# A change to a kernel

A Trainium2 kernel in raw Bass. Each change is traced through the code before it is run; then its result is given, and at the end why.

## The inputs

From the reference program:

~~~python
kernel_name = 'mk_gnn_preln_d4_gnn_r16_0a44e4'
~~~

The reference program's inputs, by name, type and shape:

~~~text
x: float32 [6250, 128]
src: int32 [200000]
dst: int32 [200000]
edge_type_8: int32 [200000]
edge_weight1: float32 [200000, 1]
L0_gnn_W: float32 [128, 256]
L0_gnn_b: float32 [128]
L1_gnn_W1: float32 [128, 128]
L1_gnn_b1: float32 [128]
L1_gnn_W2: float32 [128, 1]
L1_gnn_b2: float32 [1]
L1_gnn_W4: float32 [128, 128]
L1_gnn_b4: float32 [128]
L2_gnn_Wp: float32 [128, 128]
L2_gnn_bp: float32 [128]
L2_gnn_Wl: float32 [128, 128]
L2_gnn_bl: float32 [128]
L2_gnn_Wr: float32 [128, 128]
L3_gnn_weight: float32 [8, 128, 128]
L3_gnn_loop_weight: float32 [128, 128]
~~~

## The kernel

This version passes the check below. Parts that the changes do not touch are left out, as marked.

~~~python
import concourse.bass as bass
from concourse import mybir
from concourse.alu_op_type import AluOpType as ALU
from contextlib import ExitStack
import itertools
ACT = mybir.ActivationFunctionType
AXX = mybir.AxisListType.X
F32, I32, U32, BF16 = mybir.dt.float32, mybir.dt.int32, mybir.dt.uint32, mybir.dt.bfloat16
P = 128
TPG = 4
WIN = 64
CH = 4
NSLOT = 10
HP_SLOT = 7
HP_FIRST = 5
H3_SLOT = 5
NONE = 4
NONE_F = 3
PACK = 2
PACK_SHARE = 1168 / 1563
FIRST_SHARE = 880 / 1563
BUNDLE = 128
PACKS3 = ((4, 36), (2, 76), (1, 148))
WIN3, SLOTS3, NQ3 = 2, 16, 3
HEAD_END, HEAD_WIN, HEAD_SPAN, HEAD_BATCH = 66, 16, 11, 4
SPAN = 108
MARGIN = 64
H3 = 3 * 128 + 4
MULTIPLY_STEP = 7
KEYS3_TURNS = {3: "keys3_rows", 6: "keys3_spread", 9: "keys3_keys", 13: "keys3_total", 15: "keys3_outside"}
EARLY = 2
# ... lines 32 to 37 stand in the diff
        self.handle, self.value = handle, 0
    def up(self, by=1):
        self.value += by
        return self.value
def gnn_program(nc, ins, out):
    x_in = ins["x"]
    n_nodes, d = x_in.shape
    n_edges = ins["src"].shape[0]
    n_rel = ins["L3_gnn_weight"].shape[0]
    assert d == P
    nb = -(-n_nodes // P)
    npad = nb * P
    nt = -(-n_edges // P)
    ng = -(-nt // TPG)
    nr = -(-nt // P)
    npt = int(PACK_SHARE * nt + 1e-6) // TPG * TPG
    npg = npt // TPG
    npk = npt // PACK
    needed = [-(-(39 * (k + 1) * PACK * P + 4 * n_edges) // (2 * n_edges)) for k in range(npk)]
    bundles = []
# ... lines 58 to 62 left out
    bundle_width = [len(members) * w for members, w in zip(bundles, bundle_w)]
    col_at = [sum(bundle_width[:u]) for u in range(len(bundles))]
# ... lines 65 to 81 left out
    g_bundles = []
# ... lines 83 to 89 left out
    chunks = [(c, min(CH, nb - c)) for c in range(0, nb, CH)]
# ... lines 91 to 96 left out
    g_sections = [(v, v + sum(1 for k in itertools.takewhile(lambda k: k == g_keys[v], g_keys[v:])), *g_keys[v])
                  for v in range(len(g_keys)) if v == 0 or g_keys[v - 1] != g_keys[v]]
    chunk_at = [next((u for u, members in enumerate(bundles) if n_nodes * (members[0] * PACK) ** 2 >= ((c + m) * P + MARGIN) * nt * nt), None)
                if (c + m) * P <= floors[g_bundle_of[npg]] else None for c, m in chunks]
    ceiling = min(npad, -(-(n_nodes * npt * npt // (nt * nt) + MARGIN) // (CH * P)) * CH * P)
# ... lines 102 to 104 left out
    sections = [(u, u + sum(1 for f in itertools.takewhile(lambda f: f == forms[u], forms[u:])), *forms[u]) for u in range(len(forms))
                if u == 0 or forms[u - 1] != forms[u]]
# ... lines 107 to 114 left out
    with ExitStack() as ctx:
        def sb(name, shape, dt=F32):
            return ctx.enter_context(nc.sbuf_tensor(name, shape, dt))
        def sem(name):
            return Sem(ctx.enter_context(nc.semaphore(name)))
# ... lines 120 to 128 left out
        rblk = nr * P
        x = sb("x", [P, nb, P])
        h = sb("h", [P, nb, P])
        counts = h[:, :, :].rearrange("p b f -> p (b f)").bitcast(BF16).rearrange("p (s q w) -> p s q w", s=2, w=BUNDLE)
        acc = sb("acc", [P, 2, npad])
        rself = acc[:, 1, :].rearrange("p (b f) -> p b f", f=P)
        scratch = acc[:, :, :].rearrange("p k n -> p (k n)")
        hp_words = TPG * (2 * P + 1)
        spare = sb("rows", [P, HP_FIRST * hp_words])
        assert NSLOT * TPG * P <= HP_FIRST * hp_words
        rows = spare[:, 0:NSLOT * TPG * P].rearrange("p (a b c) -> p a b c", b=TPG, c=P)
# ... lines 140 to 147 left out
        dst_rel = sb("dst_rel", [P, rblk])
        win_node = sb("win_node", [P, ng])
        base_bint = sb("base_bint", [1, len(bundles) + len(g_bundles)], I32)
        col_node = sb("col_node", [P, len(bundles)])
# ... lines 152 to 190 left out
        at = NSR * P // 2 + n_late
# ... lines 192 to 215 left out
        base_row = oneh_words[0:1, 0:ng]
        onehb = oneh_words[:, 0:NONE * TPG * P // 2].bitcast(BF16).rearrange("p (s t w) -> p s t w", s=NONE, w=P)
        onesb = sb("onesb", [P, P], BF16)
# ... lines 219 to 229 left out
        ident = sb("ident", [P, P])
        ones = sb("ones", [P, P])
        iota_b = sb("iota_b", [P, P])
        iota_p = sb("iota_p", [P, 1])
# ... lines 234 to 241 left out
        bias0, bias1, bias4, biasp, biasl, w2 = (sb(n, [P, P]) for n in ("bias0", "bias1", "bias4", "biasp", "biasl", "w2"))
        n_inside = sb("n_inside", [P, 1])
        outside = sb("outside", [1, 1], I32)
# ... lines 245 to 247 left out
        ps = [ctx.enter_context(nc.psum_tensor(f"ps{i}", [P, 512], F32)) for i in range(8)]
        ps_t = ps[0:2]
# ... lines 250 to 254 left out
        s_wgt = sem("s_wgt")
        s_xin = [sem(f"s_xin{i}") for i in range(len(chunks))]
        s_pad = sem("s_pad")
        s_prep = sem("s_prep")
        s_prepT = sem("s_prepT")
        s_dstf = sem("s_dstf")
        s_ln = sem("s_ln")
        s_std = sem("s_std")
        s_h = sem("s_h")
        s_tr = sem("s_tr")
        s_hT = sem("s_hT")
        s_mm = sem("s_mm")
        s_node = sem("s_node")
        s_relu = sem("s_relu")
        s_tab = [sem(f"s_tab{i}") for i in range(3)]
        s_tabh = sem("s_tabh")
        s_zero = sem("s_zero")
# ... lines 272 to 312 left out
        s_hsum = sem("s_hsum")
# ... lines 314 to 319 stand in the diff
        s_park = sem("s_park")
# ... lines 321 to 324 left out
        gen_sems = [{k: ctx.enter_context(nc.semaphore(f"g{layer}_{k}")) for k in
# ... lines 326 to 343 left out
        turned = ((w0[:, 0:P], w0a), (w0[:, P:2 * P], w0b), (wp[:, :], wpT), (wl[:, :], wlT), (wr[:, :], wrT))
        edge_maps = ((f_dst, dst_rel), (f_src, idx_src), (f_rel, turned_rel), (raw_wt, turned_wt))
        n_const = s_const.up(8)
        n_pad = s_pad.up(2 + len(pads))
        n_win = s_win.up(16 * len(edge_ins) * (3 if rest_edges else 2))
# ... lines 349 to 355 stand in the diff
        stage2_at = [stage2[:, 0, :, :], stage2[:, 1, :, :], stage2_early]
        def bcast(v, m):
            return v[:, :].unsqueeze(1).to_broadcast([P, m, P])
        def rows_of(tab, c, m):
            return tab[c * P:(c + m) * P, :].rearrange("(b p) f -> p b f", p=P)
        plan = []
        bank_free, bank_held = {}, set()
        turn_at = {"bank": 0, "first": 0, "of": 6}
        x_now, x_read = {}, {}
        h_tr, h_read, h_pack, sums_read = {}, {}, {"n": 0}, {}
        h_at, hT_at = {}, {}
# ... lines 367 to 379 left out
        def give_bank(k, sem, n):
            bank_held.remove(k)
            bank_free[k] = (sem, n)
        def node_up(count=1):
            return s_node.up(count)
        def x_up(c, count=1):
            x_now[c] = s_node.up(count)
            return x_now[c]
        def plan_turn(c, m, slot):
            tr, hT = s_tr.up(), s_hT.up()
# ... lines 390 to 394 left out
        def plan_self_mm(layer, c, m, slot):
            k, free = take_bank()
            mm = s_mm.up()
            hT_free[slot] = mm
            plan.append(("self_mm", dict(layer=layer, c=c, m=m, slot=slot, hT=hT_at[c], bank=k, free=free, mm=mm)))
            return k, mm
# ... lines 401 to 409 stand in the diff
                give_bank(k, s_node, st["first"])
                tmp_free[i % 4] = (s_node, x_up(c))
# ... lines 412 to 417 left out
        def plan_split(layer, c, m, ready):
            slot = n_split["n"] % 2
            n_split["n"] += 1
            st = dict(layer=layer, c=c, m=m, slot=slot, ready=ready, free=split_free.get(slot, 0))
            st["hi"], st["sub"], st["mid"], st["sub2"], st["lo"] = s_part.up(), s_sub.up(), s_part.up(), s_sub.up(), s_lo.up()
            split_free[slot] = st["lo"]
            s_tabh.up(16)
            for part in ("split_hi", "split_mid", "split_lo"):
                plan.append((part, st))
                yield
        split_ready = {}
# ... lines 429 to 437 left out
        def plan_pre(layer, i, c, m, early=False):
# ... lines 439 to 441 left out
            plan.append(("ln_h", dict(layer=layer, i=i, c=c, m=m, nmr=n_nmr[c], x=x_now.get(c, 0), tr=h_tr.get(c, 0),
                                      read=h_read.get(c, 0), pack=h_pack["n"], store=list(h_kept), h=h_at[c])))
            x_read[c] = h_at[c]
            del n_nmr[c]
# ... lines 446 to 451 stand in the diff
            if layer == 1:
                k, free = take_bank()
                mm = s_mm.up()
                plan.append(("p_mm", dict(c=c, m=m, slot=slot, hT=hT_at[c], bank=k, free=free, mm=mm)))
                yield
                r = s_relu.up()
                plan.append(("p_out", dict(c=c, m=m, slot=slot, bank=k, mm=mm, stage=stage_free.get(slot, 0), relu=r,
                                           node=node_up())))
                give_bank(k, s_relu, r)
                stage_free[slot] = s_tab[slot].up(16 * 2)
            elif layer == 2:
                k, free = take_bank()
                mm = s_mm.up()
# ... lines 465 to 474 left out
            elif layer == 3:
                for j in range(m):
# ... lines 477 to 485 left out
                    plan.append(("rel", dict(b=c + j, j=j, slot=slot, sl=sl, hT=hT_at[c], bank=(k0, k1), free=(free0, free1),
                                             mm=(mm0, mm1), stage=rel_free.get(sl, 0), relu=r, node=nd)))
                    rel_free[sl] = s_tab[sl].up(16)
            if layer == 3:
                hT_free[slot] = s_mm.value
            else:
# ... lines 492 to 500 stand in the diff
                yield
                k, mm = plan_self_mm(3, c, m, i % 2)
                yield
                plan_self_add(3, i, c, m, k, mm)
# ... lines 505 to 565 left out
        def plan_chunk(layer, i, c, m, added=0, gen=0, early=False):
# ... lines 567 to 576 left out
        def interleave(chains):
            for _ in rounds(chains):
                pass
        def plan_edges_in():
            plan.append(("edges_f32", dict(last=s_prep.up(4))))
            n_flt = s_prep.value
            yield
            for v in range(len(edge_maps)):
                for b0 in range(0, nr, CH):
                    k, free = take_bank()
                    turned_at, copied = s_prepT.up(), s_prep.up()
                    plan.append(("edges_turn", dict(v=v, b0=b0, m=min(CH, nr - b0), bank=k, free=free, flt=n_flt,
                                                    turned=turned_at, copied=copied)))
# ... lines 590 to 605 stand in the diff
        def plan_heads(rel):
            slot_free.clear()
            n_copy, n_put, tails = {}, {}, []
            plan.append(("heads_begin", dict(tabh=s_tabh.value, node=s_node.value)))
            def scatter(g, one, row):
                e = head_of[g]
                first, last = g == heads[e][0], g == heads[e][-1]
# ... lines 613 to 616 left out
                if last:
                    k, at = e // HEAD_BATCH, e % HEAD_BATCH
# ... lines 619 to 654 left out
        def plan_edges(layer):
# ... lines 656 to 871 left out
            plan.append(("edges_begin", dict(layer=layer, tabh=s_tabh.value, tab=[s.value for s in s_tab], node=s_node.value,
# ... lines 873 to 886 stand in the diff
                steps = ((1, expand), (4, scatter), (2, hidden), (2, gates), (0, gather), (0, fetch_window), (3, onehot),
# ... lines 888 to 908 left out
            for turn in range(turns):
# ... lines 910 to 914 left out
                for waiting, n_ready in ((by_group, first_bundle + len(n_gadd)), (by_pack, len(n_added))):
                    if free and waiting and len(running) < (0, 1, 2, 2)[layer] and n_ready >= waiting[0][0]:
                        _, i, c, m = waiting.pop(0)
                        if layer == 2:
                            running.append(plan_post(2, i, c, m, s_add.value, s_gen.value))
                        else:
                            running.append(plan_chunk(layer, i, c, m, s_add.value, s_gen.value, early=True))
                        taken.add(c)
# ... lines 923 to 928 stand in the diff
                    credit += per_turn
# ... lines 930 to 959 left out
        for layer in range(4):
# ... lines 961 to 1205 left out
        def gpsimd_program(pool):
            pool.memset(ident[:, :], 0.0).then_inc(s_const.handle, 1)
            pool.memset(ones[:, :], 1.0).then_inc(s_const.handle, 1)
            pool.memset(onesb[:, :], 1.0).then_inc(s_const.handle, 1)
# ... lines 1210 to 1212 left out
            pool.iota(iota_p[:, :], [[1, 1]], base=0, channel_multiplier=1,
                      allow_small_or_imprecise_dtypes=True).then_inc(s_const.handle, 1)
            pool.iota(iota_k[:, :], [[1, n_key]], base=0, channel_multiplier=0).then_inc(s_const.handle, 1)
            pool.wait_ge(s_const.handle, n_const - 1)
# ... lines 1217 to 1223 stand in the diff
                    for k in range(3):
                        if st["tab"][k]:
                            pool.wait_ge(s_tab[k].handle, st["tab"][k])
                    if st["layer"] == 2:
                        pool.wait_ge(s_lo.handle, st["lo"])
# ... lines 1229 to 1254 left out
                elif kind == "iota_late":
                    pool.wait_ge(s_node.handle, st["node"])
                    pool.iota(iota_late, [[1, n_key]], base=0, channel_multiplier=0).then_inc(s_iota_late.handle, 1)
                elif kind == "late":
                    pool.wait_ge(s_pack.handle, st["pack"])
                    pool.iota(iota3, [[1, nb * w3]], base=0, channel_multiplier=0,
# ... lines 1261 to 1267 stand in the diff
                    if st["cnt"]:
                        pool.wait_ge(s_cnt.handle, st["cnt"])
                    pool.memset(acc[:, 0:2, c * P:(c + m) * P], 0.0).then_inc(s_zero.handle, 1)
# ... lines 1271 to 1276 left out
        def scalar_program(act):
            for t, a in weight_ins:
                act.dma_start(t[:, :], a).then_inc(s_wgt.handle, 16)
# ... lines 1280 to 1289 stand in the diff
                    act.activation(std[:, c:c + m], mv[:, c:c + m, 1], ACT.Sqrt, bias=eps_ln[:, 0:1]
                                   ).then_inc(s_std.handle, 1)
                elif kind == "ln_h":
# ... lines 1293 to 1296 left out
                    if st["x"]:
                        act.wait_ge(s_node.handle, max(st["x"], st["read"]))
# ... lines 1299 to 1344 left out
                elif kind == "edges_begin":
                    act.wait_ge(s_mm.handle, st["mm"])
                    if st["layer"] in (1, 2):
                        act.wait_ge(s_node.handle, st["node"])
                        act.wait_ge(s_relu.handle, st["relu"])
# ... lines 1350 to 1356 stand in the diff
                    for k in range(2):
                        act.wait_ge(s_cst[k].handle, st["store"][k])
                elif kind in ("split_hi", "split_mid", "split_lo"):
                    c, m = st["c"], st["m"]
                    rest = (rest0 if st["layer"] == 0 else rest2)[:, st["slot"], 0:m, :]
                    if kind == "split_hi":
                        act.wait_ge((s_h if st["layer"] == 0 else s_relu).handle, st["ready"])
# ... lines 1364 to 1439 left out
        def vector_program(dve):
            dve.memset(x[:, nb - 1, :], 0.0).then_inc(s_pad.handle, 1)
            dve.memset(h3[:, :, 3 * P:H3], 1.0).then_inc(s_pad.handle, 1)
# ... lines 1443 to 1454 stand in the diff
                    dve.tensor_copy(f_dst, raw_dst).then_inc(s_prep.handle, 1)
                    dve.tensor_copy(f_rel, raw_typ).then_inc(s_prep.handle, 1)
                    dve.wait_ge(s_prep.handle, n - 1)
                    dve.scalar_tensor_tensor(out=f_rel, in0=f_src, scalar=float(n_rel), in1=f_rel,
                                             op0=ALU.mult, op1=ALU.add).then_inc(s_prep.handle, 1)
                elif kind == "edges_turn":
                    b0, m = st["b0"], st["m"]
# ... lines 1462 to 1467 stand in the diff
                    c, m = st["c"], st["m"]
# ... lines 1469 to 1549 left out
                elif kind == "edges_begin" and st["layer"] in (1, 2):
                    dve.wait_ge(s_node.handle, st["node"])
                    dve.wait_ge(s_relu.handle, st["relu"])
                    if st["layer"] == 1:
                        dve.wait_ge(s_tabh.handle, st["tabh"])
# ... lines 1555 to 1557 left out
                elif kind == "iota_late":
                    dve.tensor_scalar(idx_late, idx_src[:, npt0:npt], P - 1, None, ALU.bitwise_and)
# ... lines 1560 to 1570 stand in the diff
                    c, m = st["c"], st["m"]
                    rest = (rest0 if st["layer"] == 0 else rest2)[:, st["slot"], 0:m, :]
                    if kind == "split_hi":
                        if st["free"]:
                            dve.wait_ge(s_lo.handle, st["free"])
                        dve.wait_ge(s_part.handle, st["hi"])
                        dve.tensor_tensor(out=rest, in0=h[:, c:c + m, :], in1=h3[:, c:c + m, 0:P], op=ALU.subtract
                                          ).then_inc(s_sub.handle, 1)
# ... lines 1579 to 1738 left out
                elif kind == "general":
                    layer, sums, g0 = st["layer"], st["sums"], st["g0"]
                    dve.wait_ge(s_add.handle, st["add"])
                    flag = outside_flag(dve, layer)
                    with dve.If(flag):
# ... lines 1744 to 1746 left out
                        if g0:
                            general_vector(dve, layer, sums, 0, g0, True)
                        general_vector(dve, layer, sums, g0, ng, False)
                    if layer == 1:
                        for v in rows_hp:
# ... lines 1752 to 1816 stand in the diff
            for u0, u1, n_p, w, floor in sections:
                a, b = bundles[u0][0], bundles[u0][0] + (u1 - u0) * n_p
                dve.memset(wvec[:, a * PACK:b * PACK], float(w)).then_inc(s_prep.handle, 1)
            n += 2 + len(sections)
# ... lines 1821 to 1840 stand in the diff
            n += 5
            dve.wait_ge(s_prep.handle, n)
            dve.tensor_tensor(out=f_in, in0=f_in, in1=u_blk.bitcast(F32), op=ALU.mult).then_inc(s_prep.handle, 1)
            dve.scalar_tensor_tensor(out=key[:, :], in0=f_blk, scalar=1.0, in1=key[:, :], op0=ALU.add, op1=ALU.add
                                     ).then_inc(s_prep.handle, 1)
            dve.wait_ge(s_prep.handle, n + 2)
            dve.tensor_tensor(out=key[:, :], in0=key[:, :], in1=f_in, op=ALU.mult).then_inc(s_prep.handle, 1)
            dve.tensor_scalar(gi, gd, 0.0, None, ALU.is_ge).then_inc(s_prep.handle, 1)
            dve.wait_ge(s_prep.handle, n + 4)
            dve.tensor_scalar(key[:, :], key[:, :], 1.0, None, ALU.subtract).then_inc(s_prep.handle, 1)
            n += 5
            assert n == st["prep"]
            dve.scalar_tensor_tensor(out=gi, in0=gd, scalar=float(P), in1=gi, op0=ALU.is_lt, op1=ALU.mult
                                     ).then_inc(s_prep.handle, 1)
            dve.wait_ge(s_prep.handle, n + 1)
# ... lines 1856 to 1862 stand in the diff
            at = 9 * nt3
            return tmp_words[0:1, at:at + nt3], tmp_words[0:1, at + nt3:at + nt3 + len(bundles3) * SLOTS3]
        def heads_row():
            at = 10 * nt3 + len(bundles3) * SLOTS3 + nth - nt3
# ... lines 1867 to 1869 left out
        def vector_keys3_rows(dve):
            first_row, first_col = rows3()
            n_packs = len(packs3)
            at = 8 * nt3
            absolute = tmp_words[0:1, at:at + nt3]
            pack_abs, pack_off, pack_far = (tmp_words[0:1, k * nt3:k * nt3 + n_packs] for k in (4, 5, 6))
            base = tmp_words[0:1, 7 * nt3:7 * nt3 + len(bundles3)]
# ... lines 1877 to 1922 left out
        def vector_keys3_keys(dve, st):
# ... lines 1924 to 1969 left out
            dve.tensor_scalar(key3[:, nt3:nth], head_key, 1.0, None, ALU.subtract).then_inc(s_key3.handle, 1)
            dve.drain().then_inc(s_key3.handle, 1)
        def vector_self_add(dve, st):
            layer, i, c, m = st["layer"], st["i"], st["c"], st["m"]
            xc = x[:, c:c + m, :]
# ... lines 1975 to 1984 stand in the diff
                    dve.wait_ge(st["tmp"][0].handle, st["tmp"][1])
                dve.tensor_tensor(out=tmp[:, tk, 0:m, :], in0=v, in1=bcast(bias4, m), op=ALU.add).then_inc(s_node.handle, 1)
                dve.wait_ge(s_node.handle, st["first"])
                dve.wait_ge(s_h.handle, st["read"])
# ... lines 1989 to 2000 left out
        def vector_post(dve, st):
# ... lines 2002 to 2021 left out
            elif layer == 2:
# ... lines 2023 to 2028 left out
                dve.wait_ge(s_node.handle, st["first"])
# ... lines 2030 to 2033 left out
                dve.memset(acc[:, 0, c * P:(c + m) * P], 0.0).then_inc(s_zero.handle, 1)
            else:
# ... lines 2036 to 2051 stand in the diff
                        pe.wait_ge(st["free"][0].handle, st["free"][1])
                    for j in range(m):
# ... lines 2054 to 2073 stand in the diff
                    pe.wait_ge(s_h.handle, st["h"])
                    if st["pst"]:
                        pe.wait_ge(s_hT.handle, st["pst"])
# ... lines 2077 to 2280 left out
                        general_tensor(pe, st["layer"], st["sums"])
# ... lines 2282 to 2306 left out
~~~

## The check

Each version is built for the chip and then run in the instruction-level simulator with its race detector on. The run must end, and the outputs must be finite and agree with the reference within bounds. A version can fail by a data race, a semaphore race, a deadlock, NaN or inf, wrong values, a read of memory that it has not written, or a refusal by the build. The simulator fills memory that was never written with NaN and refuses most reads of bytes that still belong to an earlier tile. The race detector takes semaphore waits and drains, with what follows from them, as order. Queue order serves between TensorE's matmuls and transposes, except in the row-tile case below; on another engine it does not order a compute instruction's write after an earlier compute instruction's read, whatever the distance. It also counts as data races, when nothing orders them, two engines on one PSUM bank and 32-partition quadrant, reads included; two matmuls from different row tiles of one tiling mode into one bank and quadrant; and two Pool instructions in which different Q7 cores both read or both write the same 16 partitions, the cores being counted from each operand's start partition. A wait on an engine's compute instruction covers its earlier compute instructions. Most reads of SBUF or PSUM bytes last written under another tensor's name are refused, padding included.

## Change 1, to the kernel above

~~~diff
--- before.py
+++ after.py
@@ -32,6 +32,7 @@
 NQS = 3
 NSR = 4
 N_PREP = 17
+WEIGHTS_ROUND, EDGES_ROUND = 4, 6
 EPS_LN, EPS_NORM = 1e-5, 1e-12
 class Sem:
     def __init__(self, handle):
@@ -314,6 +315,8 @@
         s_hrel = sem("s_hrel")
         s_idxh = sem("s_idxh")
         s_clean = sem("s_clean")
+        s_rows = sem("s_rows")
+        s_bias0 = sem("s_bias0")
         s_part = sem("s_part")
         s_sub = sem("s_sub")
         s_lo = sem("s_lo")
@@ -349,7 +352,7 @@
         n_wgt = s_wgt.up(16 * (len(weight_ins) + len(row_ins)))
         for i, (c, m) in enumerate(chunks):
             s_xin[i].up(16 * ((1 if c + m < nb or m > 1 else 0) + (1 if c + m == nb else 0)))
-        n_turned = [(s_prepT.up(), s_prep.up()) for _ in turned]
+        n_turned = []
         tiles = [min(TPG, nt - g * TPG) for g in range(ng)]
         node_banks = ps[2:8]
         hT_at_slot = [hT[:, 0, :], hT[:, 1, :], hT_early]
@@ -401,9 +404,8 @@
         def plan_self_add(layer, i, c, m, k, mm):
             st = dict(layer=layer, i=i, c=c, m=m, bank=k, mm=mm, x=x_now.get(c, 0), read=x_read.get(c, 0))
             if layer == 0:
-                st["first"] = x_up(c)
-                give_bank(k, s_node, st["first"])
-                x_up(c)
+                st["bias"] = s_bias0.value
+                give_bank(k, s_node, x_up(c))
             elif layer == 1:
                 st["tmp"] = tmp_free.get(i % 4)
                 st["first"] = node_up()
@@ -446,6 +448,9 @@
             if layer in (1, 3):
                 s_tabh.up(16)
             yield
+            if layer == 0:
+                plan.append(("add_bias0", dict(c=c, m=m, h=h_at[c], done=s_bias0.up())))
+                yield from plan_split(layer, c, m, h_at[c])
             slot = EARLY if early else next(turn_slots) % 2
             plan_turn(c, m, slot)
             yield
@@ -492,9 +497,9 @@
                 k, mm = plan_self_mm(layer, c, m, slot)
                 yield
                 plan_self_add(layer, i, c, m, k, mm)
-                if layer != 1 and not early:
+                if layer == 2 and not early:
                     yield
-                    yield from plan_split(layer, c, m, h_at[c] if layer == 0 else split_ready[c])
+                    yield from plan_split(layer, c, m, split_ready[c])
         def plan_late_self():
             for i, (c, m) in enumerate(chunks):
                 plan_turn(c, m, i % 2)
@@ -590,16 +595,36 @@
                     give_bank(k, s_prep, copied)
                     yield
         n_dstf = s_dstf.up(16)
-        interleave([plan_edges_in()] + [plan_pre(0, i, c, m) for i, (c, m) in enumerate(chunks)])
-        plan.append(("park", dict(turned=s_prep.value, done=s_park.up(16 * 2))))
-        win = dict(start=s_prep.value, lo=s_lo.value, tr=s_hT.value, node=s_node.value)
-        win["base"] = s_prep.up(4 + 4 * len(sections) + 2 * len(g_sections))
-        win["bcast"] = s_prepT.up()
-        win["prep"] = s_prep.up(N_PREP + len(sections))
+        turn_at["first"], turn_at["of"] = 0, 3
+        win = {}
+        def plan_setup():
+            for _ in range(WEIGHTS_ROUND):
+                yield
+            plan.append(("weights", dict()))
+            n_turned.extend((s_prepT.up(), s_prep.up()) for _ in turned)
+            for _ in range(EDGES_ROUND - WEIGHTS_ROUND):
+                yield
+            for k, _ in enumerate(plan_edges_in()):
+                if k == -(-nr // CH):
+                    win["dst"] = s_prep.value
+                    plan.append(("rows", win))
+                yield
+            plan.append(("park", dict(turned=s_prep.value, done=s_park.up(16 * 2))))
+            win["start"], win["rows"], win["bcast"] = s_prep.value, s_rows.up(4 + 4 * len(sections) + 2 * len(g_sections)), s_prepT.up()
+            yield
+            plan.append(("spread", win))
+            yield
+            win["base"] = s_prep.value
+            plan.append(("sources", win))
+            win["src"] = s_prep.up(4 + len(sections))
+            win["prep"] = s_prep.up(N_PREP - 4)
+        interleave([plan_setup()] + [plan_pre(0, i, c, m) for i, (c, m) in enumerate(chunks)])
+        win["lo"] = s_lo.value
         win["inside"] = s_prep.up(2)
         win["total"] = s_prepT.up()
         win["all"] = s_prep.up()
         plan.append(("windows", win))
+        turn_at["first"], turn_at["of"] = 0, 6
         slot_free = {slot: (s_park, s_park.value) for slot in range(H3_SLOT)}
         taken = set()
         n_scat_head = {}
@@ -873,14 +898,16 @@
                                              relu=s_relu.value, hT=s_hT.value, mm=s_mm.value, h=s_h.value, sub=s_sub.value,
                                              lo=s_lo.value)))
             if layer == 0:
-                for g in range(g0, min(g0 + 2, ng)):
+                for g in range(g0, min(g0 + H3_SLOT, ng)):
                     gather(g)
                 plan.append(("clear", dict(all=win["all"])))
-                s_zero.up()
+                s_zero.up(2)
+                n_cleared = s_zero.value
             if layer == 3:
                 for g in range(g0, g0 + 3):
                     gather(g)
-            plan.append(("cleared", dict(zero=s_zero.value)))
+            if layer:
+                plan.append(("cleared", dict(zero=s_zero.value)))
             if layer:
                 plan_general(layer, sums, g0)
             if layer == 1:
@@ -923,6 +950,8 @@
                 running[:] = [chain for chain in running if next(chain, "end") != "end"]
                 if layer == 1 and turn == NONE:
                     plan.append(("iota_late", dict(node=s_node.value, iota=s_iota_late.up())))
+                if layer == 0 and turn == 1:
+                    plan.append(("cleared", dict(zero=n_cleared)))
                 if layer == 2 and turn in KEYS3_TURNS:
                     plan.append((KEYS3_TURNS[turn], keys3))
                 if layer != 1 or turn > NONE:
@@ -1217,7 +1246,16 @@
             pool.affine_select(out=ident[:, :], in_=ident[:, :], compare_op=ALU.not_equal, fill=1.0,
                                base=0, pattern=[[-1, P]], channel_multiplier=1).then_inc(s_const.handle, 1)
             for kind, st in plan:
-                if kind == "windows":
+                if kind == "add_bias0":
+                    c, m = st["c"], st["m"]
+                    pool.wait_ge(s_h.handle, st["h"])
+                    if c == 0:
+                        pool.wait_ge(s_wgt.handle, n_wgt)
+                    pool.tensor_tensor(out=x[:, c:c + m, :], in0=x[:, c:c + m, :], in1=bcast(bias0, m), op=ALU.add
+                                       ).then_inc(s_bias0.handle, 1)
+                elif kind == "rows":
+                    gpsimd_rows(pool, st)
+                elif kind == "windows":
                     pool.wait_ge(s_prep.handle, st["start"])
                 elif kind == "edges_begin":
                     pool.wait_ge(s_tabh.handle, st["tabh"])
@@ -1261,7 +1299,7 @@
                               allow_small_or_imprecise_dtypes=True).then_inc(s_iota3.handle, 1)
                 elif kind == "clear":
                     pool.wait_ge(s_prep.handle, st["all"])
-                    pool.memset(acc[:, :, :], 0.0).then_inc(s_zero.handle, 1)
+                    pool.memset(acc[:, 0, :], 0.0).then_inc(s_zero.handle, 1)
                 elif kind == "post_mm" and st["layer"] == 0:
                     c, m = st["c"], st["m"]
                     pool.wait_ge(s_mm.handle, st["mm"])
@@ -1280,10 +1318,21 @@
             for t, a in row_ins:
                 act.dma_start(t[:, :], a.partition_broadcast(P)).then_inc(s_wgt.handle, 16)
             act.wait_ge(s_const.handle, n_const)
-            act.wait_ge(s_wgt.handle, n_wgt)
             for kind, st in plan:
-                if kind == "windows":
+                if kind == "weights":
+                    act.wait_ge(s_wgt.handle, n_wgt)
+                elif kind == "edges_begin" and st["layer"] == 0:
+                    act.wait_ge(s_mm.handle, st["mm"])
+                    act.wait_ge(s_tabh.handle, st["tabh"])
+                    act.wait_ge(s_sub.handle, st["sub"])
+                    n_col = BUNDLE - min(bundle_width)
+                    for k in range(2):
+                        act.activation(counts[:, k, :, BUNDLE - n_col:BUNDLE], iota_b[:, 0:n_col].unsqueeze(1).to_broadcast([P, nb, n_col]),
+                                       ACT.Relu, scale=0.0).then_inc(s_clean.handle, 1)
+                elif kind == "clear":
                     act.wait_ge(s_prep.handle, st["all"])
+                    act.activation(acc[:, 1, :].rearrange("p (b f) -> p b f", f=P), iota_b[:, :].unsqueeze(1).to_broadcast([P, nb, P]),
+                                   ACT.Relu, scale=0.0).then_inc(s_zero.handle, 1)
                 elif kind == "ln_stats":
                     c, m = st["c"], st["m"]
                     act.wait_ge(s_ln.handle, st["aggr"])
@@ -1350,7 +1399,7 @@
                     elif st["layer"] == 0:
                         act.wait_ge(s_tabh.handle, st["tabh"])
                         act.wait_ge(s_sub.handle, st["sub"])
-                        act.wait_ge(s_clean.handle, 1)
+                        act.wait_ge(s_clean.handle, 2)
                 elif kind == "edges_end":
                     act.wait_ge(s_add.handle, st["add"])
                     act.wait_ge(s_mm.handle, st["mm"])
@@ -1443,12 +1492,13 @@
             for v, fill in pads:
                 dve.memset(v[:, body:rblk], fill).then_inc(s_pad.handle, 1)
             dve.wait_ge(s_const.handle, n_const)
-            for (_, dstv), (turned_at, _) in zip(turned, n_turned):
-                dve.wait_ge(s_prepT.handle, turned_at)
-                dve.tensor_copy(dstv[:, :], ps_t[1][:, 0:P]).then_inc(s_prep.handle, 1)
-            dve.wait_ge(s_wgt.handle, n_wgt)
             for kind, st in plan:
-                if kind == "edges_f32":
+                if kind == "weights":
+                    for (_, dstv), (turned_at, _) in zip(turned, n_turned):
+                        dve.wait_ge(s_prepT.handle, turned_at)
+                        dve.tensor_copy(dstv[:, :], ps_t[1][:, 0:P]).then_inc(s_prep.handle, 1)
+                    dve.wait_ge(s_wgt.handle, n_wgt)
+                elif kind == "edges_f32":
                     n = st["last"]
                     dve.wait_ge(s_win.handle, n_win)
                     dve.tensor_copy(f_src, raw_src).then_inc(s_prep.handle, 1)
@@ -1462,6 +1512,8 @@
                     dve.wait_ge(s_prepT.handle, st["turned"])
                     dve.tensor_copy(edge_maps[st["v"]][1][:, b0 * P:(b0 + m) * P], node_banks[st["bank"]][:, 0:m * P]
                                     ).then_inc(s_prep.handle, 1)
+                elif kind == "sources":
+                    vector_sources(dve, st)
                 elif kind == "windows":
                     vector_windows(dve, st)
                 elif kind == "ln_stats":
@@ -1560,11 +1612,6 @@
                     dve.drain()
                     dve.tensor_copy(src_row_late, idx_late)
                     dve.drain()
-                elif kind == "edges_begin" and st["layer"] == 0:
-                    dve.wait_ge(s_mm.handle, st["mm"])
-                    dve.wait_ge(s_tabh.handle, st["tabh"])
-                    dve.wait_ge(s_sub.handle, st["sub"])
-                    dve.memset(counts[:, :, :, min(bundle_width):BUNDLE], 0.0).then_inc(s_clean.handle, 1)
                 elif kind == "edges_begin" and st["layer"] == 3:
                     dve.wait_ge(s_late.handle, s_late.value)
                 elif kind in ("split_hi", "split_mid"):
@@ -1752,65 +1799,61 @@
                             last = dve.memset(v[:, :, 2 * P:2 * P + 1], 1.0)
                         last.then_inc(s_onecol.handle, 1)
                     dve.drain().then_inc(s_gen.handle, 1)
+        row_at = list(itertools.accumulate((npk, npk, len(bundles) + len(g_bundles), npk, (sum(bundle_width) + 1) // 2), initial=0))
+        assert row_at[-1] <= 3 * rblk
         def window_rows():
-            at = 6 * npt + ng * TPG
-            col_words = (sum(bundle_width) + 1) // 2
-            return scratch[0:1, at:at + npk], scratch[0:1, at + npk:at + npk + col_words].bitcast(BF16)
-        def vector_windows(dve, st):
-            half = 512 * PACK
+            return scratch[0:1, row_at[3]:row_at[4]], scratch[0:1, row_at[4]:row_at[5]].bitcast(BF16)
+        def gpsimd_rows(pool, st):
             gd = dst_rel[:, 0:ng * TPG].rearrange("p (g t) -> p g t", t=TPG)
             pd = dst_rel[:, 0:npt].rearrange("p (k t) -> p k t", t=PACK)
-            u_blk, u_row = (scratch[:, k * npt:(k + 1) * npt].bitcast(U32) for k in range(2))
-            f_blk, wvec, f_in = (scratch[:, k * npt:(k + 1) * npt] for k in (2, 3, 4))
-            gi = scratch[:, 5 * npt:5 * npt + ng * TPG].rearrange("p (g t) -> p g t", t=TPG)
-            n_in = 5 * npt + ng * TPG
             pack_row, col_row = window_rows()
-            offset = scratch[0:1, 0:npk]
-            far = scratch[0:1, npk:2 * npk]
-            bundle_row = scratch[0:1, 2 * npk:2 * npk + len(bundles) + len(g_bundles)]
+            offset, far, bundle_row = (scratch[0:1, row_at[k]:row_at[k + 1]] for k in range(3))
             first = pd[0:1, :, 0]
-            n = st["start"]
-            dve.wait_ge(s_dstf.handle, n_dstf)
-            dve.wait_ge(s_prep.handle, n)
+            n = 0
+            pool.wait_ge(s_prep.handle, st["dst"])
             for u0, u1, n_p, w, floor in sections:
                 a, b = bundles[u0][0], bundles[u0][0] + (u1 - u0) * n_p
-                dve.tensor_scalar(bundle_row[:, u0:u1], first[:, a:b].rearrange("p (u n) -> p u n", n=n_p)[:, :, 0],
-                                  float(ceiling - P), float(floor), ALU.min, ALU.max).then_inc(s_prep.handle, 1)
+                pool.tensor_scalar(bundle_row[:, u0:u1], first[:, a:b].rearrange("p (u n) -> p u n", n=n_p)[:, :, 0],
+                                  float(ceiling - P), float(floor), ALU.min, ALU.max).then_inc(s_rows.handle, 1)
             for v0, v1, n_g, floor in g_sections:
                 a, b = g_bundles[v0][0], g_bundles[v0][0] + (v1 - v0) * n_g
-                dve.tensor_scalar(bundle_row[:, len(bundles) + v0:len(bundles) + v1],
+                pool.tensor_scalar(bundle_row[:, len(bundles) + v0:len(bundles) + v1],
                                   gd[0:1, a:b, 0].rearrange("p (v n) -> p v n", n=n_g)[:, :, 0], float(npad - P), float(floor),
-                                  ALU.min, ALU.max).then_inc(s_prep.handle, 1)
+                                  ALU.min, ALU.max).then_inc(s_rows.handle, 1)
             n += len(g_sections)
-            dve.wait_ge(s_prep.handle, n + len(sections))
+            pool.wait_ge(s_rows.handle, n + len(sections))
             for v0, v1, n_g, _ in g_sections:
                 a, b = g_bundles[v0][0], g_bundles[v0][0] + (v1 - v0) * n_g
-                dve.tensor_copy(base_row[:, a:b].rearrange("p (v n) -> p v n", n=n_g),
+                pool.tensor_copy(base_row[:, a:b].rearrange("p (v n) -> p v n", n=n_g),
                                 bundle_row[:, len(bundles) + v0:len(bundles) + v1].unsqueeze(2).to_broadcast([1, v1 - v0, n_g])
-                                ).then_inc(s_prep.handle, 1)
+                                ).then_inc(s_rows.handle, 1)
             n += len(g_sections)
             for u0, u1, n_p, w, floor in sections:
                 a, b = bundles[u0][0], bundles[u0][0] + (u1 - u0) * n_p
-                dve.tensor_tensor(out=offset[:, a:b].rearrange("p (u n) -> p u n", n=n_p),
+                pool.tensor_tensor(out=offset[:, a:b].rearrange("p (u n) -> p u n", n=n_p),
                                   in0=first[:, a:b].rearrange("p (u n) -> p u n", n=n_p),
                                   in1=bundle_row[:, u0:u1].unsqueeze(2).to_broadcast([1, u1 - u0, n_p]), op=ALU.subtract
-                                  ).then_inc(s_prep.handle, 1)
-            dve.wait_ge(s_prep.handle, n + 2 * len(sections))
+                                  ).then_inc(s_rows.handle, 1)
+            pool.wait_ge(s_rows.handle, n + 2 * len(sections))
             for u0, u1, n_p, w, floor in sections:
                 a, b = bundles[u0][0], bundles[u0][0] + (u1 - u0) * n_p
-                dve.tensor_tensor(
+                pool.tensor_tensor(
                     out=col_row[:, col_at[u0]:col_at[u0] + (b - a) * w].rearrange("p (k w) -> p k w", w=w),
                     in0=offset[:, a:b].unsqueeze(2).to_broadcast([1, b - a, w]),
-                    in1=iota_b[0:1, 0:w].unsqueeze(1).to_broadcast([1, b - a, w]), op=ALU.add).then_inc(s_prep.handle, 1)
-                dve.tensor_scalar(far[:, a:b], offset[:, a:b], float(P - w), 4.0 * npad, ALU.is_gt, ALU.mult
-                                  ).then_inc(s_prep.handle, 1)
-            dve.tensor_scalar(pack_row, offset, 0.0, 4.0 * npad, ALU.is_lt, ALU.mult).then_inc(s_prep.handle, 1)
-            dve.wait_ge(s_prep.handle, n + 4 * len(sections) + 1)
-            dve.tensor_tensor(out=far, in0=far, in1=pack_row, op=ALU.add).then_inc(s_prep.handle, 1)
-            dve.wait_ge(s_prep.handle, n + 4 * len(sections) + 2)
-            dve.tensor_tensor(out=pack_row, in0=first, in1=far, op=ALU.add).then_inc(s_prep.handle, 1)
-            dve.tensor_copy(base_bint[:, :], bundle_row).then_inc(s_prep.handle, 1)
-            dve.wait_ge(s_prep.handle, st["base"])
+                    in1=iota_b[0:1, 0:w].unsqueeze(1).to_broadcast([1, b - a, w]), op=ALU.add).then_inc(s_rows.handle, 1)
+                pool.tensor_scalar(far[:, a:b], offset[:, a:b], float(P - w), 4.0 * npad, ALU.is_gt, ALU.mult
+                                  ).then_inc(s_rows.handle, 1)
+            pool.tensor_scalar(pack_row, offset, 0.0, 4.0 * npad, ALU.is_lt, ALU.mult).then_inc(s_rows.handle, 1)
+            pool.wait_ge(s_rows.handle, n + 4 * len(sections) + 1)
+            pool.tensor_tensor(out=far, in0=far, in1=pack_row, op=ALU.add).then_inc(s_rows.handle, 1)
+            pool.wait_ge(s_rows.handle, n + 4 * len(sections) + 2)
+            pool.tensor_tensor(out=pack_row, in0=first, in1=far, op=ALU.add).then_inc(s_rows.handle, 1)
+            pool.tensor_copy(base_bint[:, :], bundle_row).then_inc(s_rows.handle, 1)
+        def vector_sources(dve, st):
+            u_blk, u_row = (scratch[:, k * npt:(k + 1) * npt].bitcast(U32) for k in range(2))
+            f_blk, wvec, f_in = (scratch[:, k * npt:(k + 1) * npt] for k in (2, 3, 4))
+            dve.wait_ge(s_prepT.handle, st["bcast"])
+            dve.wait_ge(s_prep.handle, st["start"])
             n = st["base"]
             dve.tensor_scalar(u_blk, idx_src[:, 0:npt], 7, None, ALU.logical_shift_right).then_inc(s_prep.handle, 1)
             dve.tensor_scalar(u_row, idx_src[:, 0:npt], P - 1, None, ALU.bitwise_and).then_inc(s_prep.handle, 1)
@@ -1821,20 +1864,29 @@
             dve.wait_ge(s_prep.handle, n)
             dve.tensor_copy(f_blk, u_blk).then_inc(s_prep.handle, 1)
             dve.tensor_copy(src_row, u_row).then_inc(s_prep.handle, 1)
+        def vector_windows(dve, st):
+            half = 512 * PACK
+            gd = dst_rel[:, 0:ng * TPG].rearrange("p (g t) -> p g t", t=TPG)
+            pd = dst_rel[:, 0:npt].rearrange("p (k t) -> p k t", t=PACK)
+            u_blk = scratch[:, 0:npt].bitcast(U32)
+            f_blk, wvec, f_in = (scratch[:, k * npt:(k + 1) * npt] for k in (2, 3, 4))
+            gi = scratch[:, 5 * npt:5 * npt + ng * TPG].rearrange("p (g t) -> p g t", t=TPG)
+            n_in = 5 * npt + ng * TPG
+            n = st["src"] - 2
+            dve.wait_ge(s_dstf.handle, n_dstf)
             dve.wait_ge(s_lo.handle, st["lo"])
-            dve.wait_ge(s_prepT.handle, st["bcast"])
-            dve.tensor_copy(col_node[:, :], ps[3][:, 0:len(bundles)]).then_inc(s_prep.handle, 1)
+            dve.tensor_copy(col_node[:, :], ps[5][:, 448:448 + len(bundles)]).then_inc(s_prep.handle, 1)
             dve.tensor_tensor(out=key[:, 0:half].rearrange("p (k t) -> p k t", t=PACK), in0=pd[:, 0:512, :],
-                              in1=ps[1][:, 0:512].unsqueeze(2).to_broadcast([P, 512, PACK]), op=ALU.subtract
+                              in1=ps[6][:, 0:512].unsqueeze(2).to_broadcast([P, 512, PACK]), op=ALU.subtract
                               ).then_inc(s_prep.handle, 1)
             dve.tensor_tensor(out=key[:, half:npt].rearrange("p (k t) -> p k t", t=PACK), in0=pd[:, 512:npk, :],
-                              in1=ps[2][:, 0:npk - 512].unsqueeze(2).to_broadcast([P, npk - 512, PACK]), op=ALU.subtract
+                              in1=ps[7][:, 0:npk - 512].unsqueeze(2).to_broadcast([P, npk - 512, PACK]), op=ALU.subtract
                               ).then_inc(s_prep.handle, 1)
             n += 5
             dve.wait_ge(s_prep.handle, n)
-            dve.tensor_tensor(out=gd, in0=gd, in1=ps[0][:, 0:ng].unsqueeze(2).to_broadcast([P, ng, TPG]),
+            dve.tensor_tensor(out=gd, in0=gd, in1=ps[5][:, 0:ng].unsqueeze(2).to_broadcast([P, ng, TPG]),
                               op=ALU.subtract).then_inc(s_prep.handle, 1)
-            dve.tensor_scalar(win_node[:, :], ps[0][:, 0:ng], iota_p[:, 0:1], None, ALU.add).then_inc(s_prep.handle, 1)
+            dve.tensor_scalar(win_node[:, :], ps[5][:, 0:ng], iota_p[:, 0:1], None, ALU.add).then_inc(s_prep.handle, 1)
             dve.tensor_scalar(f_in, key[:, :], 0.0, None, ALU.is_ge).then_inc(s_prep.handle, 1)
             dve.tensor_tensor(out=u_blk.bitcast(F32), in0=key[:, :], in1=wvec, op=ALU.is_lt).then_inc(s_prep.handle, 1)
             dve.tensor_tensor(out=f_blk, in0=f_blk, in1=wvec, op=ALU.mult).then_inc(s_prep.handle, 1)
@@ -1856,7 +1908,7 @@
             dve.tensor_reduce(out=n_inside[:, :], in_=scratch[:, 4 * npt:n_in], axis=AXX, op=ALU.add
                               ).then_inc(s_prep.handle, 1)
             dve.wait_ge(s_prepT.handle, st["total"])
-            dve.tensor_scalar(outside[:, :], ps_t[0][0:1, 0:1], -1.0, float(n_edges + npt * P), ALU.mult, ALU.add
+            dve.tensor_scalar(outside[:, :], ps[7][0:1, 128:129], -1.0, float(n_edges + npt * P), ALU.mult, ALU.add
                               ).then_inc(s_prep.handle, 1)
             dve.wait_ge(s_prep.handle, st["all"])
         def rows3():
@@ -1975,10 +2027,8 @@
             v = node_banks[st["bank"]][:, 0:m * P].rearrange("p (b f) -> p b f", f=P)
             dve.wait_ge(s_mm.handle, st["mm"])
             if layer == 0:
-                dve.wait_ge(s_h.handle, st["read"])
+                dve.wait_ge(s_bias0.handle, st["bias"])
                 dve.tensor_tensor(out=xc, in0=v, in1=xc, op=ALU.add).then_inc(s_node.handle, 1)
-                dve.wait_ge(s_node.handle, st["first"])
-                dve.tensor_tensor(out=xc, in0=xc, in1=bcast(bias0, m), op=ALU.add).then_inc(s_node.handle, 1)
             elif layer == 1:
                 tk = i % 4
                 if st["tmp"]:
@@ -2036,16 +2086,17 @@
                 dve.tensor_tensor(out=xc, in0=v, in1=xc, op=ALU.add).then_inc(s_node.handle, 1)
         def tensor_program(pe):
             pe.wait_ge(s_const.handle, n_const)
-            pe.wait_ge(s_wgt.handle, n_wgt)
-            copied = 0
-            for (srcv, _), (_, n) in zip(turned, n_turned):
-                if copied:
+            for kind, st in plan:
+                if kind == "weights":
+                    pe.wait_ge(s_wgt.handle, n_wgt)
+                    copied = 0
+                    for (srcv, _), (_, n) in zip(turned, n_turned):
+                        if copied:
+                            pe.wait_ge(s_prep.handle, copied)
+                        pe.transpose(ps_t[1][:, 0:P], srcv, ident[:, :]).then_inc(s_prepT.handle, 1)
+                        copied = n
                     pe.wait_ge(s_prep.handle, copied)
-                pe.transpose(ps_t[1][:, 0:P], srcv, ident[:, :]).then_inc(s_prepT.handle, 1)
-                copied = n
-            pe.wait_ge(s_prep.handle, copied)
-            for kind, st in plan:
-                if kind == "edges_turn":
+                elif kind == "edges_turn":
                     b0, m, bank = st["b0"], st["m"], node_banks[st["bank"]]
                     pe.wait_ge(s_prep.handle, st["flt"])
                     if st["free"]:
@@ -2054,20 +2105,19 @@
                         blk = edge_maps[st["v"]][0][:, (b0 + j) * P:(b0 + j + 1) * P]
                         last = pe.transpose(bank[:, j * P:(j + 1) * P], blk, ident[:, :])
                     last.then_inc(s_prepT.handle, 1)
-                elif kind == "windows":
+                elif kind == "spread":
                     pack_row, col_row = window_rows()
-                    pe.wait_ge(s_hT.handle, st["tr"])
-                    pe.wait_ge(s_node.handle, st["node"])
-                    pe.wait_ge(s_prep.handle, st["base"])
-                    pe.matmul(ps[0][:, 0:ng], ones[0:1, :], base_row[:, :], start=True, stop=True)
-                    pe.matmul(ps[1][:, 0:512], ones[0:1, :], pack_row[:, 0:512], start=True, stop=True)
-                    pe.matmul(ps[2][:, 0:npk - 512], ones[0:1, :], pack_row[:, 512:npk], start=True, stop=True)
+                    pe.wait_ge(s_rows.handle, st["rows"])
+                    pe.matmul(ps[5][:, 0:ng], ones[0:1, :], base_row[:, :], start=True, stop=True)
+                    pe.matmul(ps[6][:, 0:512], ones[0:1, :], pack_row[:, 0:512], start=True, stop=True)
+                    pe.matmul(ps[7][:, 0:npk - 512], ones[0:1, :], pack_row[:, 512:npk], start=True, stop=True)
                     for u, width in enumerate(bundle_width):
-                        last = pe.matmul(ps[3][0:width, u:u + 1], col_row[:, col_at[u]:col_at[u] + width], onesb[0:1, 0:1],
+                        last = pe.matmul(ps[5][0:width, 448 + u:449 + u], col_row[:, col_at[u]:col_at[u] + width], onesb[0:1, 0:1],
                                          start=True, stop=True)
                     last.then_inc(s_prepT.handle, 1)
+                elif kind == "windows":
                     pe.wait_ge(s_prep.handle, st["inside"])
-                    pe.matmul(ps_t[0][:, 0:1], ones[:, :], n_inside[:, :], start=True, stop=True).then_inc(s_prepT.handle, 1)
+                    pe.matmul(ps[7][:, 128:129], ones[:, :], n_inside[:, :], start=True, stop=True).then_inc(s_prepT.handle, 1)
                     pe.wait_ge(s_prep.handle, st["all"])
                 elif kind == "turn":
                     c, m, slot = st["c"], st["m"], st["slot"]
~~~

### Trace

1. Hunks in order.
- Constants 4 and 6. New semaphores `s_rows`, `s_bias0`. `n_turned` is filled later.
- `plan_self_add`, layer 0: one `x_up`, with a `bias` count.
- `plan_pre`: `add_bias0` and the split come before the turn. The later split is kept for layer 2 only.
- Setup: `turn_at` 0/3, then `plan_setup` (weights, edges, rows, spread, sources), then `turn_at` 0/6.
- Layer 0: gathers up to `H3_SLOT`; `s_zero.up(2)`; "cleared" moves to turn 1.
- Pool: `add_bias0`, `gpsimd_rows`, clear of `acc[:, 0, :]`.
- ACT: "weights", a new layer-0 "edges_begin", "clear" of `acc[:, 1, :]`; the old `s_clean` wait goes from 1 to 2.
- DVE: weights in the plan, `vector_sources`, counts memset removed, windows read `ps[5]`, `ps[6]`, `ps[7]` instead of `ps[0..3]`; one self add.
- PE: weights in the plan, "spread" writes `ps[5..7]`, total in `ps[7][:, 128:129]`.

2. Weights. Setup yields four times and plans "weights" on its fifth turn. A pre chain goes through ln, `add_bias0` with split (three yields), then turn, then `plan_self_mm`. With one step per chain per round, setup first, weights come before the first `self_mm`; `rounds` itself is left out. PE waits `copied` at the end of the block, so `w0a` and the rest are written before later PE items. `ps_t[1]` is released the same way. ACT's early `s_wgt` wait is gone, and the printed layer-0 ln code reads no weight.

3. `add_bias0`. Is x read by ACT or DVE while Pool rewrites it? `pool.wait_ge(s_h.handle, st["h"])` covers ACT's ln_h read, and that chain runs through the statistics. `bias0` is covered by the `n_wgt` wait at c == 0, the first chunk on the Pool queue. DVE then waits `s_bias0` at `st["bias"]`, perhaps higher than its own chunk needs, but only counting items already in the plan. The removed `read` wait follows from it. Both operands are SBUF, legal for Pool. Closed.

4. `s_rows` count, with s sections and g g_sections: first loops s+g, waited at g+s; base_row g and offset s, waited at 2g+2s; col_row and far 2s plus pack_row 1, waited at 2g+4s+1; far 1, waited at +2; two more. The total is 2g+4s+4, which equals the `up`. `win["dst"]` is taken at k = ceil(nr/CH), after k = 0 for edges_f32 and one yield per dst block, so it includes every dst copy.

5. `s_prep` count. Sources: 2 + s + 2 = 4 + s, equal to `up(4 + len(sections))`. Windows start at `src - 2`, add col_node and two keys, then n += 5 gives src + 3; the rest is `N_PREP - 4` = 13. It agrees.

6. Scratch. nt is 1563 from the shares, npt 1168, npk 584, ng 391, nr 13, rblk 1664. Rows are asserted below 3·1664 = 4992. Sources write indices 0 to 3, that is 0:4672, after `s_prepT` at bcast (PE has read the rows) and after all edge turns. `f_in`, which passes 4992, is written in windows after `s_dstf`. The raw and f placements are left out. `base_bint` readers are covered: PE's spread waits `s_rows`, DVE sources wait bcast, and `all` follows.

7. Banks. Setup takes `turn_at` 0 of 3, so node banks 0 to 2, that is `ps[2:5]`. Spread takes 5, 6, 7 with no bank wait, which matches that reading; `take_bank` is left out. DVE reads follow the `s_prepT` wait in sources. Total, at column 128 of `ps[7]`, clears npk − 512 = 72 columns. The `start=True` column matmuls in `ps[5]` clear bits, not data, so the base data survive. No race there.

8. Are all bytes that windows read written? `ps[5][:, 0:ng]` has 128 partitions from `ones[0:1, :]`: yes, columns 0:391. `ps[6]` 0:512 and `ps[7]` 0:72: yes. The column part is written as `ps[5][0:width, 448 + u:449 + u]`, only `width` partitions each, and read as `ps[5][:, 448:448 + len(bundles)]`, all 128.

9. Is width always 128? It is `len(members) * w`. `needed` for the last pack k = 583: (39·584·256 + 4E)/(2E) with E near 200,000 gives about 16.6, so 17; a bundle of seven such packs is 119 wide and an eighth would pass 128. The exact forms are left out, but `BUNDLE - min(bundle_width)` in the new ACT branch is an operand length and must be positive. So the narrowest bundle leaves partitions unwritten in its column.

10. Who wrote those bytes earlier? Before the change the read was `ps[3]`, node bank 1, which edge turns and self matmuls had filled over 128 partitions and up to `m * P` = 512 columns. Now setup is held to `ps[2:5]`, weights use `ps[1]`, and columns 448 up of `ps[5]` get only the narrow matmuls. The Trainium skill's PSUM page says a matmul sets the bits of a quadrant's inactive partitions but leaves their data untouched. So `dve.tensor_copy(col_node[:, :], ps[5][:, 448:448 + len(bundles)])` reads never-written words. No printed memset of `ps[5]` precedes it.

11. Remaining places. The new ACT `edges_begin` branch stands above the old one, so the changed `s_clean` wait of 2 is unreachable: it sat in the later `edges_begin`. ACT's later writes into counts, if any overlap columns from the narrowest width up, may follow ACT's clear by queue order only; the writers of counts are left out, so this stays a possible race. `activation` with scale 0 and Relu on finite iota gives zeros; both clears wait `all`. `s_zero.up(2)` matches Pool plus ACT.

12. Ranking. The `col_node` read is certain on every schedule and comes in windows, before the layer-0 edge work that uses counts. The NaN filling would be copied into `col_node`, so NaN is the next nearest label, then the counts race. The forecast is a read of PSUM that was never written, on the partitions above each bundle's width.

Verdict before the run: it reads memory that it has not written, or goes out of bounds (chance of passing: 17 in 100).

### Result

The version read memory that it had not written, or went out of bounds.

~~~text
RuntimeError: Attempt to read data for psum tensor ps5 (id: 6) accessed memory that's partially uninitialized
~~~

## Trying a fix

Step 10 found it: `ps5` is partially uninitialized in the columns from 448, read whole for `col_node`. A full-height matmul there must precede the narrow ones. Step 11's unreachable wait of 2 on `s_clean` is mended too, directly after ACT's clears.

~~~diff
--- before.py
+++ after.py
@@ -1330,4 +1330,5 @@
                         act.activation(counts[:, k, :, BUNDLE - n_col:BUNDLE], iota_b[:, 0:n_col].unsqueeze(1).to_broadcast([P, nb, n_col]),
                                        ACT.Relu, scale=0.0).then_inc(s_clean.handle, 1)
+                    act.wait_ge(s_clean.handle, 2)
                 elif kind == "clear":
                     act.wait_ge(s_prep.handle, st["all"])
@@ -2110,4 +2111,5 @@
                     pe.wait_ge(s_rows.handle, st["rows"])
                     pe.matmul(ps[5][:, 0:ng], ones[0:1, :], base_row[:, :], start=True, stop=True)
+                    pe.matmul(ps[5][:, 448:448 + len(bundles)], ones[0:1, :], base_row[:, 0:len(bundles)], start=True, stop=True)
                     pe.matmul(ps[6][:, 0:512], ones[0:1, :], pack_row[:, 0:512], start=True, stop=True)
                     pe.matmul(ps[7][:, 0:npk - 512], ones[0:1, :], pack_row[:, 512:npk], start=True, stop=True)
~~~

The added matmul writes all 128 partitions of every `col_node` column with finite bases; the narrow matmuls then overwrite their own rows, in queue order and before the counted increment. Rows below a bundle's width likely meet zeroed counts, as stale finite rows did before. The `s_clean` wait needs only ACT's own two increments, so it cannot deadlock. The remaining risk is a second fault in left-out lines: scratch overlap, banks or the new `edges_begin` order. Chance of passing: 66 in 100.

The patched version passed the check.

The run confirms that writing columns 448 and up over 128 partitions ends the refused read; the patched version was not run on a chip. This cures the fault that the check named and takes back nothing of the change. A full-height matmul is not the only cure: any write of those rows that is ordered before the read would end the refusal. The forecast's "rows below a bundle's width" are the partitions numbered from the width up, which the narrow matmuls do not write. Step 11's race rests on left-out writers of `counts`, so the need of the wait on `s_clean` is unproven. The forecast's stale finite rows and zeroed counts are guesses too.

## Why change 1 failed

The check's rule decides: memory must be written before a `tensor_copy` reads it, and a full-height copy needs every partition of its columns written, by one write or by several. The old bank's likely earlier users protected this read. The matmul gives the remaining rows finite base values, no meaning. By the PSUM page, data persists on a chip, so unrepaired code would copy what the bank held; whether any `col_node` reader uses those rows is left out.

The trace in hindsight. The deciding steps were 8 to 10: the partition extent of the write against that of the read, then who had filled the old bank. Step 7's account of which banks setup takes, and step 10's of who had filled the old bank, rested on the left-out `take_bank`; the result agrees with them. Step 9 took the bundle form from `needed` because the bundle lines are left out; the message fits widths below 128. Step 11's doubt about ACT's later writes into `counts` stays open: the patched version adds a reachable wait, and the failing run stopped at another fault, so neither run shows whether the wait was needed.

To carry over. When a PSUM result moves to another bank, compare the partitions each matmul writes with those the reader takes, and ask whether the old bank's earlier users had been filling the difference.
